# A change to a kernel

A Trainium2 kernel in Tile for eight cores. Each change is traced through the code before it is run; then its result is given, and at the end why.

## The inputs

From the reference program:

~~~python
kernel_name = 'mk_xattn_ffn_d1_seqx_r4_37f202'
~~~

The reference program's inputs, by name, type and shape, before any split over the cores:

~~~text
x: bfloat16 [8, 112, 256]
ctx_1024: bfloat16 [8, 375, 256]
L0_ffn_gate_w: bfloat16 [256, 8]
L0_ffn_w1: bfloat16 [8, 256, 1024]
L0_ffn_b1: bfloat16 [8, 1024]
L0_ffn_w2: bfloat16 [8, 1024, 256]
L0_ffn_b2: bfloat16 [8, 256]
~~~

## The kernel

This version passes the check below.

~~~python
from concourse import mybir
from concourse.replica_groups import CoreAddress, get_dma_mask_from_physical, logical_to_physical_core_id
F32 = mybir.dt.float32
F16 = mybir.dt.float16
BF = mybir.dt.bfloat16
U32 = mybir.dt.uint32
I32 = mybir.dt.int32
ACTF = mybir.ActivationFunctionType
OP = mybir.AluOpType
AX = mybir.AxisListType
T, D, V, E, FF = 112, 256, 375, 8, 1024
NB, JB = 3, 16
CAP = NB * JB
NB2 = 4
MW = 2 * NB * JB + 2
VP, VJ = 125, 3
G = E + 1
EPS = 1e-5
NARM = 512
ALL8 = ("core_a", "core_b", "hbm")
def input_shard_spec():
    return {
        "x": (ALL8, None, None),
        "ctx_1024": (ALL8, None, None),
        "L0_ffn_w1": (ALL8, None, None),
        "L0_ffn_b1": (ALL8, None),
        "L0_ffn_w2": (ALL8, None, None),
        "L0_ffn_b2": (ALL8, None),
    }
def peer_masks(chip, node):
    phys = [logical_to_physical_core_id(8 * chip + r, node) for r in range(8)]
    return [get_dma_mask_from_physical(phys[r], phys[0]) for r in range(1, 8)]
def kernel(tc, ins, outs):
    nc = tc.nc
    x_in, ctx_in = ins["x"], ins["ctx_1024"]
    gw_in = ins["L0_ffn_gate_w"]
    w1_in, b1_in, w2_in, b2_in = (ins["L0_ffn_" + n] for n in ("w1", "b1", "w2", "b2"))
    out = outs[0]
    pe, dve, act, pool = nc.tensor, nc.vector, nc.scalar, nc.gpsimd
    with (
        tc.sbuf_pool(name="sb", bufs=1) as sb,
        tc.psum_pool(name="psH", bufs=3) as psH,
        tc.psum_pool(name="psY", bufs=3) as psY,
        tc.psum_pool(name="psC", bufs=1) as psC,
    ):
        recv = sb.tile([128, E, MW], BF, name="recv")
        recv_t = recv[:, :, :2 * CAP].rearrange("p r (k i j) -> p r k i j", k=2, i=NB)
        recv2 = sb.tile([128, E, 2, NB2, JB], BF, name="recv2")
        yr2 = sb.tile([128, NB2, D], BF, name="yrb")
        every2 = sb.tile([T, E, D], BF, name="every2")
        yr = [sb.tile([128, D], BF, name=f"yr{i}") for i in range(NB)]
        every = sb.tile([T, E, D], BF, name="every")
        shared = [recv[:], *[t[:] for t in yr], every[:], recv2[:], yr2[:], every2[:]]
        def dummies(n, cols=512):
            d_ps = psY.tile([128, 512], F32, name="d_ps", tag="y")
            for _ in range(n):
                pe.matmul(d_ps[:, :cols], lhsT=zeros[:, :128], rhs=zeros[:, :cols], start=True, stop=True)
        with (
            tc.collective(replica_groups=[list(range(8))], shared_outs=shared, sems=NB + 5) as cc,
            tc.manual_schedule(),
        ):
            ctx = sb.tile([VP, VJ, D], BF, name="ctx")
            nc.sync.dma_start(out=ctx[:], in_=ctx_in[0].rearrange("(p j) d -> p j d", j=VJ))
            x_sb = sb.tile([T, D], BF, name="x_sb")
            nc.scalar.dma_start(out=x_sb[:], in_=x_in[0])
            gw = sb.tile([128, 2, E], BF, name="gw")
            nc.sync.dma_start(out=gw[:], in_=gw_in[:, :].rearrange("(k p) e -> p k e", p=128))
            b1r = sb.tile([8, 128], BF, name="b1r")
            nc.sync.dma_start(out=b1r[:], in_=b1_in[0].rearrange("(c p) -> c p", p=128))
            b2r = sb.tile([1, D], BF, name="b2r")
            nc.sync.dma_start(out=b2r[:], in_=b2_in[:, :])
            w1 = sb.tile([128, 2, FF], BF, name="w1")
            nc.sync.dma_start(out=w1[:], in_=w1_in[0].rearrange("(k p) f -> p k f", p=128))
            w2 = sb.tile([128, 8, D], BF, name="w2")
            nc.sync.dma_start(out=w2[:], in_=w2_in[0].rearrange("(c p) d -> p c d", p=128))
            zeros = sb.tile([128, 512], BF, name="zeros")
            dve.memset(zeros[:], 0.0)
            avg = sb.tile([128, 128], BF, name="avg")
            dve.memset(avg[:], 1.0 / D)
            ident = sb.tile([128, 128], BF, name="ident")
            pool.memset(ident[:], 1.0)
            pool.affine_select(out=ident[:], in_=ident[:], compare_op=OP.is_equal, fill=0.0,
                               base=0, pattern=[[-1, 128]], channel_multiplier=1)
            identh = sb.tile([128, 128], F16, name="identh")
            dve.tensor_copy(out=identh[:], in_=ident[:])
            mhalf = sb.tile([T, 1], F32, name="mhalf")
            dve.memset(mhalf[:], -0.5)
            ones_h = sb.tile([1, 128], F16, name="ones_h")
            dve.memset(ones_h[:], 1.0)
            ones_t = sb.tile([T, 128], F16, name="ones_t")
            dve.memset(ones_t[:], 1.0)
            ones_b = sb.tile([1, 128], BF, name="ones_b")
            dve.memset(ones_b[:], 1.0)
            gch = sb.tile([128, 2, G], F16, name="gch")
            dve.memset(gch[:], 1.0 / D)
            gcl = sb.tile([128, 2, G], F16, name="gcl")
            dve.memset(gcl[:], 0.0)
            utri = sb.tile([T, T], F16, name="utri")
            pool.memset(utri[:], 1.0)
            pool.affine_select(out=utri[:], in_=utri[:], compare_op=OP.is_ge, fill=0.0,
                               base=0, pattern=[[1, T]], channel_multiplier=-1)
            iota_e = sb.tile([T, E], U32, name="iota_e")
            pool.iota(iota_e[:], pattern=[[1, E]], base=0, channel_multiplier=0)
            base_e = sb.tile([1, E], F16, name="base_e")
            pool.iota(base_e[:], pattern=[[128, E]], base=0, channel_multiplier=0,
                      allow_small_or_imprecise_dtypes=True)
            dummies(3)
            st1 = sb.tile([T, 6], F32, name="st1")
            dve.bn_stats(out=st1[:], in_=x_sb[:])
            mv1 = sb.tile([T, 2], F32, name="mv1")
            dve.bn_aggr(out=mv1[:], in_=st1[:])
            xch = sb.tile([T, D], F16, name="xch")
            dve.tensor_scalar(out=xch[:], in0=x_sb[:], scalar1=mv1[:, 0:1], scalar2=None, op0=OP.subtract)
            xcl = sb.tile([T, D], F16, name="xcl")
            dve.scalar_tensor_tensor(out=xcl[:], in0=x_sb[:], scalar=mv1[:, 0:1], in1=xch[:],
                                     op0=OP.subtract, op1=OP.subtract)
            nmx1 = sb.tile([T, 1], F32, name="nmx1")
            rs1 = sb.tile([T, 1], F32, name="rs1")
            pool.tensor_scalar(out=rs1[:], in0=mv1[:, 1:2], scalar1=EPS, scalar2=None, op0=OP.add)
            pool.tensor_tensor(out=rs1[:], in0=rs1[:], in1=mhalf[:], op=OP.pow)
            nrs1 = sb.tile([T, 1], F32, name="nrs1")
            pool.tensor_scalar(out=nrs1[:], in0=rs1[:], scalar1=-1.0, scalar2=None, op0=OP.mult)
            pool.tensor_scalar(out=nmx1[:], in0=mv1[:, 0:1], scalar1=-1.0, scalar2=None, op0=OP.mult)
            iota_s = sb.tile([T, NB, E, JB], F16, name="iota_s")
            pool.iota(iota_s[:], pattern=[[JB, NB], [128, E], [1, JB]], base=1, channel_multiplier=0,
                      allow_small_or_imprecise_dtypes=True)
            ctxT = sb.tile([128, 2, VJ, VP], BF, name="ctxT")
            cps = []
            for k in range(2):
                c_ps = psH.tile([128, VJ, 128], BF, name="c_ps", tag="h")
                for j in range(VJ):
                    pe.transpose(c_ps[:, j, :VP], ctx[:, j, k * 128:(k + 1) * 128], ident[:VP, :VP])
                cps.append(c_ps)
            xh_ps = psC.tile([128, 2, T], F16, name="xh_ps", tag="c0")
            for k in range(2):
                pe.transpose(xh_ps[:, k, :], xch[:, k * 128:(k + 1) * 128], identh[:T, :T])
            xl_ps = psC.tile([128, 2, T], F16, name="xl_ps", tag="c1")
            for k in range(2):
                pe.transpose(xl_ps[:, k, :], xcl[:, k * 128:(k + 1) * 128], identh[:T, :T])
            dve.tensor_copy(out=ctxT[:, 0, :, :], in_=cps[0][:, :, :VP])
            act.copy(out=ctxT[:, 1, :, :], in_=cps[1][:, :, :VP])
            xhT = sb.tile([128, 2, T], F16, name="xhT")
            dve.tensor_copy(out=xhT[:], in_=xh_ps[:])
            xlT = sb.tile([128, 2, T], F16, name="xlT")
            dve.tensor_copy(out=xlT[:], in_=xl_ps[:])
            s_ps = psH.tile([T, VJ, VP], F32, name="s_ps", tag="h")
            for n, (lhs, k) in enumerate(((xhT, 0), (xlT, 0), (xhT, 1), (xlT, 1))):
                pe.matmul(s_ps[:], lhsT=lhs[:, k, :], rhs=ctxT[:, k, :, :], start=(n == 0), stop=(n == 3))
            gm_ps = psY.tile([128, E], F32, name="gm_ps", tag="y")
            for k in range(2):
                pe.matmul(gm_ps[:], lhsT=avg[:], rhs=gw[:, k, :], start=(k == 0), stop=(k == 1))
            gc = sb.tile([128, 2, E], F32, name="gc")
            dve.tensor_tensor(out=gc[:], in0=gw[:], in1=gm_ps[:, None, :].broadcast_to([128, 2, E]), op=OP.subtract)
            dve.tensor_copy(out=gch[:, :, :E], in_=gc[:])
            dve.tensor_tensor(out=gcl[:, :, :E], in0=gc[:], in1=gch[:, :, :E], op=OP.subtract)
            cg_ps = psY.tile([VP, VJ, G], F32, name="cg_ps", tag="y")
            for j in range(VJ):
                for n, (g, k) in enumerate(((gch, 0), (gch, 1), (gcl, 0), (gcl, 1))):
                    pe.matmul(cg_ps[:, j, :], lhsT=ctxT[:, k, j, :], rhs=g[:, k, :], start=(n == 0), stop=(n == 3))
            xg_ps = psY.tile([T, E], F32, name="xg_ps", tag="y")
            terms = [(a, g, k) for a, g in ((xhT, gch), (xhT, gcl), (xlT, gch)) for k in range(2)]
            for n, (a, g, k) in enumerate(terms):
                pe.matmul(xg_ps[:], lhsT=a[:, k, :], rhs=g[:, k, :E], start=(n == 0), stop=(n == 5))
            nmx = sb.tile([T, 1], F32, name="nmx")
            junk = sb.tile([T, VJ, VP], BF, name="junk")
            dve.tensor_scalar(out=junk[:], in0=s_ps[:], scalar1=nrs1[:], scalar2=3.0e38,
                              op0=OP.mult, op1=OP.min, accum_out=nmx[:])
            prob = sb.tile([T, VJ, VP], F16, name="prob")
            ssum = sb.tile([T, 1], F32, name="ssum")
            act.activation(out=prob[:], in_=s_ps[:], func=ACTF.Exp, bias=nmx[:], scale=rs1[:], accum_out=ssum[:])
            cgh = sb.tile([VP, VJ, G], F16, name="cgh")
            dve.tensor_copy(out=cgh[:], in_=cg_ps[:])
            cgl = sb.tile([VP, VJ, G], F16, name="cgl")
            dve.tensor_tensor(out=cgl[:], in0=cg_ps[:], in1=cgh[:], op=OP.subtract)
            xl = sb.tile([T, G], F32, name="xl")
            dve.memset(xl[:, E:G], 0.0)
            dve.tensor_copy(out=xl[:, :E], in_=xg_ps[:])
            pT_ps = psC.tile([VP, VJ, T], F16, name="pT_ps", tag="c0")
            for j in range(VJ):
                pe.transpose(pT_ps[:, j, :], prob[:, j, :], identh[:T, :T])
            rsum = sb.tile([T, 1], F32, name="rsum")
            dve.reciprocal(out=rsum[:], in_=ssum[:])
            dgh = sb.tile([T, T], F16, name="dgh")
            dve.tensor_scalar(out=dgh[:], in0=identh[:T, :T], scalar1=ssum[:], scalar2=None, op0=OP.mult)
            pT = sb.tile([VP, VJ, T], F16, name="pT")
            dve.tensor_copy(out=pT[:], in_=pT_ps[:])
            u_ps = psY.tile([T, D], F32, name="u_ps", tag="y")
            pe.matmul(u_ps[:], lhsT=dgh[:], rhs=x_sb[:], start=True, stop=False)
            for j in range(VJ):
                pe.matmul(u_ps[:], lhsT=pT[:, j, :], rhs=ctx[:, j, :], start=False, stop=(j == VJ - 1))
            lp_ps = psC.tile([T, G], F32, name="lp_ps", tag="c1")
            for n, (g, j) in enumerate([(g, j) for g in (cgh, cgl) for j in range(VJ)]):
                pe.matmul(lp_ps[:], lhsT=pT[:, j, :], rhs=g[:, j, :], start=(n == 0), stop=(n == 5))
            lg = sb.tile([T, G], F32, name="lg")
            dve.scalar_tensor_tensor(out=lg[:], in0=lp_ps[:], scalar=rsum[:], in1=xl[:], op0=OP.mult, op1=OP.add)
            mx8 = sb.tile([T, 8], F32, name="mx8")
            dve.max(out=mx8[:], in_=lg[:, :E])
            d2 = sb.tile([T, 1], F32, name="d2")
            dve.tensor_scalar(out=d2[:], in0=lg[:, E:G], scalar1=lg[:, E:G], scalar2=EPS,
                              op0=OP.mult, op1=OP.subtract)
            m2 = sb.tile([T, 1], F32, name="m2")
            dve.tensor_tensor(out=m2[:], in0=lg[:, E:G], in1=mv1[:, 0:1], op=OP.add)
            ix8 = sb.tile([T, 8], U32, name="ix8")
            dve.max_index(out=ix8[:], in_max=mx8[:], in_values=lg[:, :E])
            oneh = sb.tile([T, E], F16, name="oneh")
            dve.tensor_tensor(out=oneh[:], in0=iota_e[:], in1=ix8[:, 0:1].broadcast_to([T, E]), op=OP.is_equal)
            pos_ps = psC.tile([T, E], F32, name="pos_ps", tag="c1")
            pe.matmul(pos_ps[:], lhsT=ones_h[:, :T], rhs=base_e[:], start=True, stop=False)
            pe.matmul(pos_ps[:], lhsT=utri[:], rhs=oneh[:], start=False, stop=True)
            cnt_ps = psC.tile([128, E], F32, name="cnt_ps", tag="c0")
            pe.matmul(cnt_ps[:], lhsT=ones_t[:], rhs=oneh[:], start=True, stop=True)
            sq = sb.tile([T, D], F32, name="sq")
            vs2 = sb.tile([T, 1], F32, name="vs2")
            act.activation(out=sq[:], in_=u_ps[:], func=ACTF.Square, bias=nmx1[:], scale=rsum[:], accum_out=vs2[:])
            v2 = sb.tile([T, 1], F32, name="v2")
            dve.tensor_scalar(out=v2[:], in0=vs2[:], scalar1=1.0 / D, scalar2=d2[:], op0=OP.mult, op1=OP.subtract)
            rs2 = sb.tile([T, 1], F32, name="rs2")
            pool.tensor_tensor(out=rs2[:], in0=v2[:], in1=mhalf[:], op=OP.pow)
            xc2 = sb.tile([T, D], F16, name="xc2")
            dve.tensor_scalar(out=xc2[:], in0=u_ps[:], scalar1=rsum[:], scalar2=m2[:], op0=OP.mult, op1=OP.subtract)
            x2 = sb.tile([T, D], F32, name="x2")
            act.activation(out=x2[:], in_=u_ps[:], func=ACTF.Copy, scale=rsum[:])
            junk8 = sb.tile([T, E], F32, name="junk8")
            slot = sb.tile([T, 1], F32, name="slot")
            dve.tensor_tensor_reduce(out=junk8[:], in0=pos_ps[:], in1=oneh[:], scale=1.0, scalar=0.0,
                                     op0=OP.mult, op1=OP.add, accum_out=slot[:])
            P = sb.tile([T, NB, E, JB], F16, name="P")
            msg = sb.tile([128, E, MW], BF, name="msg")
            msg_t = msg[:, :, :2 * CAP].rearrange("p r (k i j) -> p r k i j", k=2, i=NB)
            cnt8 = sb.tile([128, E], F32, name="cnt8")
            dve.max(out=cnt8[:], in_=cnt_ps[:])
            dve.tensor_copy(out=msg[:, :, 2 * CAP:], in_=cnt8[:, None, 0:1].broadcast_to([128, E, 2]))
            dve.tensor_scalar(out=P[:], in0=iota_s[:], scalar1=slot[:], scalar2=rs2[:], op0=OP.is_equal, op1=OP.mult)
            dummies(2)
            for k in range(2):
                g_ps = psH.tile([128, NB, E, JB], F32, name="g_ps", tag="h")
                pe.matmul(g_ps[:], lhsT=xc2[:, k * 128:(k + 1) * 128], rhs=P[:], start=True, stop=True)
                dst = msg_t[:, :, k, :, :].rearrange("p e i j -> p i e j")
                if k == 0:
                    dve.tensor_copy(out=dst, in_=g_ps[:])
                else:
                    act.copy(out=dst, in_=g_ps[:])
            cc.remote_dma_broadcast_einops(recv[:], msg[:], remote_sem=cc.sems[0], rearrange="R p S f -> S p R f")
            cc.wait_inc(cc.sems[0], 16, acquire=[recv[:]])
            nb = sb.tile([T, 1], F32, name="nb")
            dve.tensor_scalar(out=nb[:], in0=mx8[:, 0:1], scalar1=rs2[:], scalar2=-1.0, op0=OP.mult, op1=OP.mult)
            wsum = sb.tile([T, 1], F32, name="wsum")
            act.activation(out=junk8[:], in_=lg[:, :E], func=ACTF.Exp, bias=nb[:], scale=rs2[:], accum_out=wsum[:])
            b1T_ps = psC.tile([128, 8], BF, name="b1T_ps", tag="c1")
            pe.transpose(b1T_ps[:], b1r[:], ident[:8, :8])
            b1T = sb.tile([128, 8], F32, name="b1T")
            dve.tensor_copy(out=b1T[:], in_=b1T_ps[:])
            wt = sb.tile([T, 1], F32, name="wt")
            dve.tensor_tensor(out=wsum[:], in0=wsum[:], in1=rs2[:], op=OP.mult)
            dve.reciprocal(out=wt[:], in_=wsum[:])
            warm = sb.tile([T, 1], F32, name="warm")
            act.activation(out=warm[:], in_=rs2[:], func=ACTF.Gelu)
            y_ps = [psY.tile([128, D], F32, name=f"y_ps{i}", tag="y") for i in range(NB)]
            for i in range(NB):
                pe.matmul(y_ps[i][:], lhsT=ones_b[:], rhs=b2r[:], start=True, stop=False)
            PT = sb.tile([128, NB, T], F16, name="PT")
            pt_ps = psC.tile([128, NB, T], F16, name="pt_ps", tag="c0")
            for i in range(NB):
                pe.transpose(pt_ps[:, i, :], P[:, i, :, :], identh[:T, :T])
            dve.tensor_copy(out=PT[:], in_=pt_ps[:])
            most = sb.tile([1, E], F32, name="most")
            dve.tensor_copy(out=most[:], in_=recv[0:1, :, 2 * CAP])
            dve.max(out=most[:], in_=most[:])
            most_i = sb.tile([1, 1], I32, name="most_i")
            dve.tensor_copy(out=most_i[:], in_=most[:, 0:1])
            hT = [sb.tile([128, NB, 128], BF, name=f"hT{c}") for c in range(8)]
            def up(c):
                h_ps = psH.tile([128, NB, E, JB], F32, name="h_ps", tag="h")
                for k in range(2):
                    pe.matmul(h_ps[:], lhsT=w1[:, k, c * 128:(c + 1) * 128],
                              rhs=recv_t[:, :, k, :, :].rearrange("p r i j -> p i r j"),
                              start=(k == 0), stop=(k == 1))
                act.activation(out=hT[c][:], in_=h_ps[:].rearrange("p i r j -> p i (r j)"),
                               func=ACTF.Gelu, bias=b1T[:, c:c + 1], scale=1.0)
            def down(c):
                for i in range(NB):
                    pe.matmul(y_ps[i][:], lhsT=hT[c][:, i, :], rhs=w2[:, c, :], start=False, stop=(c == 7))
            for c in range(8):
                up(c)
                if c >= 2:
                    down(c - 2)
            down(6)
            down(7)
            yb = [sb.tile([128, D], BF, name=f"yb{i}") for i in range(NB)]
            for i in range(NB):
                if i == 1:
                    act.copy(out=yb[i][:], in_=y_ps[i][:])
                else:
                    dve.tensor_copy(out=yb[i][:], in_=y_ps[i][:])
                cc.remote_dma_broadcast_einops(yr[i][:], yb[i][:], remote_sem=cc.sems[1 + i],
                                               rearrange="R (S a) f -> S (R a) f")
                cc.wait_inc(cc.sems[1 + i], 16, acquire=[yr[i][:]])
            o_ps = psC.tile([T, D], F32, name="o_ps", tag="c1")
            for i in range(NB):
                pe.matmul(o_ps[:], lhsT=PT[:, i, :], rhs=yr[i][:], start=(i == 0), stop=(i == NB - 1))
            res = sb.tile([T, D], BF, name="res")
            dve.scalar_tensor_tensor(out=res[:], in0=o_ps[:], scalar=wt[:], in1=x2[:], op0=OP.mult, op1=OP.add)
            total = sum(bin(m).count("1") for m in peer_masks(0, 0))
            for arm in tc.SwitchCoreId([mybir.EngineType.Pool, mybir.EngineType.SP], n=NARM):
                rank = arm.logical % 8
                if rank == 0:
                    cc.wait_inc(cc.sems[NB + 1], total, acquire=[every[:]])
                    nc.sync.dma_start(out=out[0], in_=res[:])
                    nc.sync.dma_start(out=out[1:, :, :].rearrange("r p f -> p r f"), in_=every[:, 1:, :])
                else:
                    phys = logical_to_physical_core_id(arm.logical - rank, arm.node_id_4)
                    to = CoreAddress.from_physical(phys)
                    cc.remote_dma(every[:, rank, :], res[:], remote_sem=cc.sems[NB + 1], pid=to.pnc,
                                  routing_id=to.rid, dma_engine_mask=get_dma_mask_from_physical(arm.pa.phys, phys))
            over = nc.values_load(most_i[0:1, 0:1])
            with tc.If(over > CAP):
                base = sb.tile([T, D], F32, name="base")
                dve.scalar_tensor_tensor(out=base[:], in0=o_ps[:], scalar=wt[:], in1=x2[:], op0=OP.mult, op1=OP.add)
                iota2 = sb.tile([T, NB2, E, JB], F16, name="iota2")
                pool.iota(iota2[:], pattern=[[JB, NB2], [128, E], [1, JB]], base=CAP + 1, channel_multiplier=0,
                          allow_small_or_imprecise_dtypes=True)
                P2 = sb.tile([T, NB2, E, JB], F16, name="P2")
                dve.tensor_scalar(out=P2[:], in0=iota2[:], scalar1=slot[:], scalar2=rs2[:],
                                  op0=OP.is_equal, op1=OP.mult)
                msg2 = sb.tile([128, E, 2, NB2, JB], BF, name="msg2")
                for k in range(2):
                    g_ps = psH.tile([128, NB2, E, JB], F32, name="g2_ps", tag="h")
                    pe.matmul(g_ps[:], lhsT=xc2[:, k * 128:(k + 1) * 128], rhs=P2[:], start=True, stop=True)
                    dve.tensor_copy(out=msg2[:, :, k, :, :].rearrange("p e i j -> p i e j"), in_=g_ps[:])
                cc.remote_dma_broadcast_einops(recv2[:].rearrange("p r k i j -> p r (k i j)"),
                                               msg2[:].rearrange("p s k i j -> p s (k i j)"),
                                               remote_sem=cc.sems[NB + 2], rearrange="R p S f -> S p R f")
                cc.wait_inc(cc.sems[NB + 2], 16, acquire=[recv2[:]])
                PT2 = sb.tile([128, NB2, T], F16, name="PT2")
                pt_ps = psC.tile([128, NB2, T], F16, name="pt2_ps", tag="c0")
                for i in range(NB2):
                    pe.transpose(pt_ps[:, i, :], P2[:, i, :, :], identh[:T, :T])
                dve.tensor_copy(out=PT2[:], in_=pt_ps[:])
                y2_ps = [psY.tile([128, 2, D], F32, name=f"y2_ps{i}", tag="y") for i in range(2)]
                hT2 = [sb.tile([128, NB2, 128], BF, name=f"hTb{c}") for c in range(8)]
                for c in range(8):
                    h_ps = psH.tile([128, NB2, E, JB], F32, name="h2_ps", tag="h")
                    for k in range(2):
                        pe.matmul(h_ps[:], lhsT=w1[:, k, c * 128:(c + 1) * 128],
                                  rhs=recv2[:, :, k, :, :].rearrange("p r i j -> p i r j"),
                                  start=(k == 0), stop=(k == 1))
                    act.activation(out=hT2[c][:], in_=h_ps[:].rearrange("p i r j -> p i (r j)"),
                                   func=ACTF.Gelu, bias=b1T[:, c:c + 1], scale=1.0)
                for i in range(NB2):
                    pe.matmul(y2_ps[i // 2][:, i % 2, :], lhsT=ones_b[:], rhs=b2r[:], start=True, stop=False)
                    for c in range(8):
                        pe.matmul(y2_ps[i // 2][:, i % 2, :], lhsT=hT2[c][:, i, :], rhs=w2[:, c, :],
                                  start=False, stop=(c == 7))
                yb2 = sb.tile([128, NB2, D], BF, name="yb2")
                for i in range(2):
                    dve.tensor_copy(out=yb2[:, 2 * i:2 * i + 2, :], in_=y2_ps[i][:])
                cc.remote_dma_broadcast_einops(yr2[:].rearrange("p i d -> p (i d)"),
                                               yb2[:].rearrange("p i d -> p (i d)"), remote_sem=cc.sems[NB + 3],
                                               rearrange="R (S a) f -> S (R a) f")
                cc.wait_inc(cc.sems[NB + 3], 16, acquire=[yr2[:]])
                o2_ps = psY.tile([T, D], F32, name="o2_ps", tag="y")
                for i in range(NB2):
                    pe.matmul(o2_ps[:], lhsT=PT2[:, i, :], rhs=yr2[:, i, :], start=(i == 0), stop=(i == NB2 - 1))
                res2 = sb.tile([T, D], BF, name="res2")
                dve.scalar_tensor_tensor(out=res2[:], in0=o2_ps[:], scalar=wt[:], in1=base[:],
                                         op0=OP.mult, op1=OP.add)
                cc.remote_dma_broadcast_einops(every2[:], res2[:], remote_sem=cc.sems[NB + 4],
                                               repeat="R p f -> S p R f")
                cc.wait_inc(cc.sems[NB + 4], 16, acquire=[every2[:]])
                nc.sync.dma_start(out=out[:, :, :].rearrange("r p f -> p r f"), in_=every2[:])
~~~

## The check

Each version is built for the chip and then run in the instruction-level simulator with its race detector on. The run must end, and the outputs must be finite and agree with the reference within bounds. A version can fail by a data race, a semaphore race, a deadlock, NaN or inf, wrong values, a read of memory that it has not written, or a refusal by the build. The simulator fills memory that was never written with NaN and refuses most reads of bytes that still belong to an earlier tile. Tile gives a tile its slot at its first write; tiles of one tag take their slots in the order in which the code first writes them, while other ready work may be reordered; a deadlock over slots is found when the kernel is built.

## Change 1, to the kernel above

~~~diff
--- before.py
+++ after.py
@@ -51,18 +51,18 @@
         yr = [sb.tile([128, D], BF, name=f"yr{i}") for i in range(NB)]
         every = sb.tile([T, E, D], BF, name="every")
         shared = [recv[:], *[t[:] for t in yr], every[:], recv2[:], yr2[:], every2[:]]
-        def dummies(n, cols=512):
-            d_ps = psY.tile([128, 512], F32, name="d_ps", tag="y")
+        def dummies(n, ps=psY, cols=512):
+            d_ps = ps.tile([128, 512], F32, name="d_ps", tag="y" if ps is psY else "h")
             for _ in range(n):
                 pe.matmul(d_ps[:, :cols], lhsT=zeros[:, :128], rhs=zeros[:, :cols], start=True, stop=True)
         with (
             tc.collective(replica_groups=[list(range(8))], shared_outs=shared, sems=NB + 5) as cc,
             tc.manual_schedule(),
         ):
+            x_sb = sb.tile([T, D], BF, name="x_sb")
+            nc.sync.dma_start(out=x_sb[:], in_=x_in[0])
             ctx = sb.tile([VP, VJ, D], BF, name="ctx")
-            nc.sync.dma_start(out=ctx[:], in_=ctx_in[0].rearrange("(p j) d -> p j d", j=VJ))
-            x_sb = sb.tile([T, D], BF, name="x_sb")
-            nc.scalar.dma_start(out=x_sb[:], in_=x_in[0])
+            nc.scalar.dma_start(out=ctx[:], in_=ctx_in[0].rearrange("(p j) d -> p j d", j=VJ))
             gw = sb.tile([128, 2, E], BF, name="gw")
             nc.sync.dma_start(out=gw[:], in_=gw_in[:, :].rearrange("(k p) e -> p k e", p=128))
             b1r = sb.tile([8, 128], BF, name="b1r")
@@ -85,16 +85,19 @@
             dve.tensor_copy(out=identh[:], in_=ident[:])
             mhalf = sb.tile([T, 1], F32, name="mhalf")
             dve.memset(mhalf[:], -0.5)
+            one = sb.tile([T, 1], F32, name="one")
+            dve.memset(one[:], 1.0)
+            warm = sb.tile([T, 1], F32, name="warm")
+            act.activation(out=warm[:], in_=one[:], func=ACTF.Ln)
             ones_h = sb.tile([1, 128], F16, name="ones_h")
             dve.memset(ones_h[:], 1.0)
             ones_t = sb.tile([T, 128], F16, name="ones_t")
             dve.memset(ones_t[:], 1.0)
             ones_b = sb.tile([1, 128], BF, name="ones_b")
             dve.memset(ones_b[:], 1.0)
-            gch = sb.tile([128, 2, G], F16, name="gch")
-            dve.memset(gch[:], 1.0 / D)
-            gcl = sb.tile([128, 2, G], F16, name="gcl")
-            dve.memset(gcl[:], 0.0)
+            gg = sb.tile([128, 2, 2, G], F16, name="gg")
+            dve.memset(gg[:, :, 0, E:G], 1.0 / D)
+            dve.memset(gg[:, :, 1, E:G], 0.0)
             utri = sb.tile([T, T], F16, name="utri")
             pool.memset(utri[:], 1.0)
             pool.affine_select(out=utri[:], in_=utri[:], compare_op=OP.is_ge, fill=0.0,
@@ -104,7 +107,7 @@
             base_e = sb.tile([1, E], F16, name="base_e")
             pool.iota(base_e[:], pattern=[[128, E]], base=0, channel_multiplier=0,
                       allow_small_or_imprecise_dtypes=True)
-            dummies(3)
+            dummies(5)
             st1 = sb.tile([T, 6], F32, name="st1")
             dve.bn_stats(out=st1[:], in_=x_sb[:])
             mv1 = sb.tile([T, 2], F32, name="mv1")
@@ -134,6 +137,9 @@
             xh_ps = psC.tile([128, 2, T], F16, name="xh_ps", tag="c0")
             for k in range(2):
                 pe.transpose(xh_ps[:, k, :], xch[:, k * 128:(k + 1) * 128], identh[:T, :T])
+            gm_ps = psY.tile([128, E], F32, name="gm_ps", tag="y")
+            for k in range(2):
+                pe.matmul(gm_ps[:], lhsT=avg[:], rhs=gw[:, k, :], start=(k == 0), stop=(k == 1))
             xl_ps = psC.tile([128, 2, T], F16, name="xl_ps", tag="c1")
             for k in range(2):
                 pe.transpose(xl_ps[:, k, :], xcl[:, k * 128:(k + 1) * 128], identh[:T, :T])
@@ -142,25 +148,24 @@
             xhT = sb.tile([128, 2, T], F16, name="xhT")
             dve.tensor_copy(out=xhT[:], in_=xh_ps[:])
             xlT = sb.tile([128, 2, T], F16, name="xlT")
-            dve.tensor_copy(out=xlT[:], in_=xl_ps[:])
+            act.copy(out=xlT[:], in_=xl_ps[:])
             s_ps = psH.tile([T, VJ, VP], F32, name="s_ps", tag="h")
-            for n, (lhs, k) in enumerate(((xhT, 0), (xlT, 0), (xhT, 1), (xlT, 1))):
+            for n, (lhs, k) in enumerate(((xhT, 0), (xhT, 1), (xlT, 0), (xlT, 1))):
                 pe.matmul(s_ps[:], lhsT=lhs[:, k, :], rhs=ctxT[:, k, :, :], start=(n == 0), stop=(n == 3))
-            gm_ps = psY.tile([128, E], F32, name="gm_ps", tag="y")
-            for k in range(2):
-                pe.matmul(gm_ps[:], lhsT=avg[:], rhs=gw[:, k, :], start=(k == 0), stop=(k == 1))
             gc = sb.tile([128, 2, E], F32, name="gc")
             dve.tensor_tensor(out=gc[:], in0=gw[:], in1=gm_ps[:, None, :].broadcast_to([128, 2, E]), op=OP.subtract)
-            dve.tensor_copy(out=gch[:, :, :E], in_=gc[:])
-            dve.tensor_tensor(out=gcl[:, :, :E], in0=gc[:], in1=gch[:, :, :E], op=OP.subtract)
-            cg_ps = psY.tile([VP, VJ, G], F32, name="cg_ps", tag="y")
+            dve.tensor_copy(out=gg[:, :, 0, :E], in_=gc[:])
+            dve.tensor_tensor(out=gg[:, :, 1, :E], in0=gc[:], in1=gg[:, :, 0, :E], op=OP.subtract)
+            cg_ps = psY.tile([VP, VJ, 2, G], F32, name="cg_ps", tag="y")
             for j in range(VJ):
-                for n, (g, k) in enumerate(((gch, 0), (gch, 1), (gcl, 0), (gcl, 1))):
-                    pe.matmul(cg_ps[:, j, :], lhsT=ctxT[:, k, j, :], rhs=g[:, k, :], start=(n == 0), stop=(n == 3))
-            xg_ps = psY.tile([T, E], F32, name="xg_ps", tag="y")
-            terms = [(a, g, k) for a, g in ((xhT, gch), (xhT, gcl), (xlT, gch)) for k in range(2)]
-            for n, (a, g, k) in enumerate(terms):
-                pe.matmul(xg_ps[:], lhsT=a[:, k, :], rhs=g[:, k, :E], start=(n == 0), stop=(n == 5))
+                for k in range(2):
+                    pe.matmul(cg_ps[:, j, :, :], lhsT=ctxT[:, k, j, :], rhs=gg[:, k, :, :], start=(k == 0), stop=(k == 1))
+            xg_ps = psY.tile([T, 2, G], F32, name="xg_ps", tag="y")
+            for k in range(2):
+                pe.matmul(xg_ps[:], lhsT=xhT[:, k, :], rhs=gg[:, k, :, :], start=(k == 0), stop=False)
+            for k in range(2):
+                pe.matmul(xg_ps[:, 0, :], lhsT=xlT[:, k, :], rhs=gg[:, k, 0, :], start=False, stop=(k == 1))
+            dummies(3, psH)
             nmx = sb.tile([T, 1], F32, name="nmx")
             junk = sb.tile([T, VJ, VP], BF, name="junk")
             dve.tensor_scalar(out=junk[:], in0=s_ps[:], scalar1=nrs1[:], scalar2=3.0e38,
@@ -168,13 +173,14 @@
             prob = sb.tile([T, VJ, VP], F16, name="prob")
             ssum = sb.tile([T, 1], F32, name="ssum")
             act.activation(out=prob[:], in_=s_ps[:], func=ACTF.Exp, bias=nmx[:], scale=rs1[:], accum_out=ssum[:])
+            cg = sb.tile([VP, VJ, G], F32, name="cg")
+            dve.tensor_reduce(out=cg[:], in_=cg_ps[:].rearrange("p j h g -> p j g h"), op=OP.add, axis=AX.X)
             cgh = sb.tile([VP, VJ, G], F16, name="cgh")
-            dve.tensor_copy(out=cgh[:], in_=cg_ps[:])
+            dve.tensor_copy(out=cgh[:], in_=cg[:])
             cgl = sb.tile([VP, VJ, G], F16, name="cgl")
-            dve.tensor_tensor(out=cgl[:], in0=cg_ps[:], in1=cgh[:], op=OP.subtract)
+            dve.tensor_tensor(out=cgl[:], in0=cg[:], in1=cgh[:], op=OP.subtract)
             xl = sb.tile([T, G], F32, name="xl")
-            dve.memset(xl[:, E:G], 0.0)
-            dve.tensor_copy(out=xl[:, :E], in_=xg_ps[:])
+            dve.tensor_reduce(out=xl[:], in_=xg_ps[:].rearrange("p h g -> p g h"), op=OP.add, axis=AX.X)
             pT_ps = psC.tile([VP, VJ, T], F16, name="pT_ps", tag="c0")
             for j in range(VJ):
                 pe.transpose(pT_ps[:, j, :], prob[:, j, :], identh[:T, :T])
@@ -184,54 +190,55 @@
             dve.tensor_scalar(out=dgh[:], in0=identh[:T, :T], scalar1=ssum[:], scalar2=None, op0=OP.mult)
             pT = sb.tile([VP, VJ, T], F16, name="pT")
             dve.tensor_copy(out=pT[:], in_=pT_ps[:])
+            lp_ps = psC.tile([T, G], F32, name="lp_ps", tag="c1")
+            for n, (g, j) in enumerate([(g, j) for g in (cgh, cgl) for j in range(VJ)]):
+                pe.matmul(lp_ps[:], lhsT=pT[:, j, :], rhs=g[:, j, :], start=(n == 0), stop=(n == 5))
             u_ps = psY.tile([T, D], F32, name="u_ps", tag="y")
             pe.matmul(u_ps[:], lhsT=dgh[:], rhs=x_sb[:], start=True, stop=False)
             for j in range(VJ):
                 pe.matmul(u_ps[:], lhsT=pT[:, j, :], rhs=ctx[:, j, :], start=False, stop=(j == VJ - 1))
-            lp_ps = psC.tile([T, G], F32, name="lp_ps", tag="c1")
-            for n, (g, j) in enumerate([(g, j) for g in (cgh, cgl) for j in range(VJ)]):
-                pe.matmul(lp_ps[:], lhsT=pT[:, j, :], rhs=g[:, j, :], start=(n == 0), stop=(n == 5))
             lg = sb.tile([T, G], F32, name="lg")
             dve.scalar_tensor_tensor(out=lg[:], in0=lp_ps[:], scalar=rsum[:], in1=xl[:], op0=OP.mult, op1=OP.add)
             mx8 = sb.tile([T, 8], F32, name="mx8")
             dve.max(out=mx8[:], in_=lg[:, :E])
             d2 = sb.tile([T, 1], F32, name="d2")
-            dve.tensor_scalar(out=d2[:], in0=lg[:, E:G], scalar1=lg[:, E:G], scalar2=EPS,
-                              op0=OP.mult, op1=OP.subtract)
+            dve.tensor_scalar(out=d2[:], in0=lg[:, E:G], scalar1=lg[:, E:G], scalar2=-1.0, op0=OP.mult, op1=OP.mult)
+            ix8 = sb.tile([T, 8], U32, name="ix8")
+            dve.max_index(out=ix8[:], in_max=mx8[:], in_values=lg[:, :E])
+            nd2 = sb.tile([T, 1], F32, name="nd2")
+            dve.tensor_scalar(out=nd2[:], in0=d2[:], scalar1=EPS, scalar2=None, op0=OP.add)
+            oneh = sb.tile([T, E], F16, name="oneh")
+            dve.tensor_tensor(out=oneh[:], in0=iota_e[:], in1=ix8[:, 0:1].broadcast_to([T, E]), op=OP.is_equal)
             m2 = sb.tile([T, 1], F32, name="m2")
             dve.tensor_tensor(out=m2[:], in0=lg[:, E:G], in1=mv1[:, 0:1], op=OP.add)
-            ix8 = sb.tile([T, 8], U32, name="ix8")
-            dve.max_index(out=ix8[:], in_max=mx8[:], in_values=lg[:, :E])
-            oneh = sb.tile([T, E], F16, name="oneh")
-            dve.tensor_tensor(out=oneh[:], in0=iota_e[:], in1=ix8[:, 0:1].broadcast_to([T, E]), op=OP.is_equal)
-            pos_ps = psC.tile([T, E], F32, name="pos_ps", tag="c1")
+            pos_ps = psC.tile([T, E], F32, name="pos_ps", tag="c0")
             pe.matmul(pos_ps[:], lhsT=ones_h[:, :T], rhs=base_e[:], start=True, stop=False)
             pe.matmul(pos_ps[:], lhsT=utri[:], rhs=oneh[:], start=False, stop=True)
-            cnt_ps = psC.tile([128, E], F32, name="cnt_ps", tag="c0")
+            cnt_ps = psC.tile([128, E], F32, name="cnt_ps", tag="c1")
             pe.matmul(cnt_ps[:], lhsT=ones_t[:], rhs=oneh[:], start=True, stop=True)
             sq = sb.tile([T, D], F32, name="sq")
             vs2 = sb.tile([T, 1], F32, name="vs2")
             act.activation(out=sq[:], in_=u_ps[:], func=ACTF.Square, bias=nmx1[:], scale=rsum[:], accum_out=vs2[:])
-            v2 = sb.tile([T, 1], F32, name="v2")
-            dve.tensor_scalar(out=v2[:], in0=vs2[:], scalar1=1.0 / D, scalar2=d2[:], op0=OP.mult, op1=OP.subtract)
+            x2 = sb.tile([T, D], F32, name="x2")
+            dve.tensor_scalar(out=x2[:], in0=u_ps[:], scalar1=rsum[:], scalar2=None, op0=OP.mult)
+            lnv = sb.tile([T, 1], F32, name="lnv")
+            act.activation(out=lnv[:], in_=vs2[:], func=ACTF.Ln, bias=nd2[:], scale=1.0 / D)
             rs2 = sb.tile([T, 1], F32, name="rs2")
-            pool.tensor_tensor(out=rs2[:], in0=v2[:], in1=mhalf[:], op=OP.pow)
-            xc2 = sb.tile([T, D], F16, name="xc2")
-            dve.tensor_scalar(out=xc2[:], in0=u_ps[:], scalar1=rsum[:], scalar2=m2[:], op0=OP.mult, op1=OP.subtract)
-            x2 = sb.tile([T, D], F32, name="x2")
-            act.activation(out=x2[:], in_=u_ps[:], func=ACTF.Copy, scale=rsum[:])
+            act.activation(out=rs2[:], in_=lnv[:], func=ACTF.Exp, scale=-0.5)
             junk8 = sb.tile([T, E], F32, name="junk8")
             slot = sb.tile([T, 1], F32, name="slot")
             dve.tensor_tensor_reduce(out=junk8[:], in0=pos_ps[:], in1=oneh[:], scale=1.0, scalar=0.0,
                                      op0=OP.mult, op1=OP.add, accum_out=slot[:])
             P = sb.tile([T, NB, E, JB], F16, name="P")
+            dve.tensor_scalar(out=P[:], in0=iota_s[:], scalar1=slot[:], scalar2=None, op0=OP.is_equal)
+            xc2 = sb.tile([T, D], F16, name="xc2")
+            dve.tensor_scalar(out=xc2[:], in0=x2[:], scalar1=m2[:], scalar2=rs2[:], op0=OP.subtract, op1=OP.mult)
             msg = sb.tile([128, E, MW], BF, name="msg")
             msg_t = msg[:, :, :2 * CAP].rearrange("p r (k i j) -> p r k i j", k=2, i=NB)
             cnt8 = sb.tile([128, E], F32, name="cnt8")
             dve.max(out=cnt8[:], in_=cnt_ps[:])
             dve.tensor_copy(out=msg[:, :, 2 * CAP:], in_=cnt8[:, None, 0:1].broadcast_to([128, E, 2]))
-            dve.tensor_scalar(out=P[:], in0=iota_s[:], scalar1=slot[:], scalar2=rs2[:], op0=OP.is_equal, op1=OP.mult)
-            dummies(2)
+            dummies(3, psH)
             for k in range(2):
                 g_ps = psH.tile([128, NB, E, JB], F32, name="g_ps", tag="h")
                 pe.matmul(g_ps[:], lhsT=xc2[:, k * 128:(k + 1) * 128], rhs=P[:], start=True, stop=True)
@@ -251,9 +258,7 @@
             b1T = sb.tile([128, 8], F32, name="b1T")
             dve.tensor_copy(out=b1T[:], in_=b1T_ps[:])
             wt = sb.tile([T, 1], F32, name="wt")
-            dve.tensor_tensor(out=wsum[:], in0=wsum[:], in1=rs2[:], op=OP.mult)
             dve.reciprocal(out=wt[:], in_=wsum[:])
-            warm = sb.tile([T, 1], F32, name="warm")
             act.activation(out=warm[:], in_=rs2[:], func=ACTF.Gelu)
             y_ps = [psY.tile([128, D], F32, name=f"y_ps{i}", tag="y") for i in range(NB)]
             for i in range(NB):
@@ -320,8 +325,7 @@
                 pool.iota(iota2[:], pattern=[[JB, NB2], [128, E], [1, JB]], base=CAP + 1, channel_multiplier=0,
                           allow_small_or_imprecise_dtypes=True)
                 P2 = sb.tile([T, NB2, E, JB], F16, name="P2")
-                dve.tensor_scalar(out=P2[:], in0=iota2[:], scalar1=slot[:], scalar2=rs2[:],
-                                  op0=OP.is_equal, op1=OP.mult)
+                dve.tensor_scalar(out=P2[:], in0=iota2[:], scalar1=slot[:], scalar2=None, op0=OP.is_equal)
                 msg2 = sb.tile([128, E, 2, NB2, JB], BF, name="msg2")
                 for k in range(2):
                     g_ps = psH.tile([128, NB2, E, JB], F32, name="g2_ps", tag="h")
~~~

### Trace

1. The diff, hunk by hunk.
- `dummies` gains `ps=psY`; its tile takes tag "y" or "h".
- `x_sb` load goes to the sync queue and `ctx` load to the scalar queue.
- New `one`; `warm` moves up and gets an `ACTF.Ln`.
- `gch`/`gcl` become `gg` [128, 2, 2, 9], with only column 8 memset.
- `dummies(5)` replaces `dummies(3)`.
- `gm_ps` (tag y) moves between the `xh_ps` and `xl_ps` transposes.
- `xlT` is copied on ScalarE; the `s_ps` matmuls are reordered.
- `cg_ps` becomes [125, 3, 2, 9], `xg_ps` [112, 2, 9]; `dummies(3, psH)` follows.
- `cg` and `xl` come from `tensor_reduce`.
- `lp_ps` (c1) moves before `u_ps` (y).
- `d2` changes sign, `nd2` is added, `pos_ps`/`cnt_ps` swap tags.
- `rs2` comes from Ln and Exp; `x2` moves to VectorE; `P` loses `rs2`; `xc2` gains it; `dummies(3, psH)`.
- The `wsum` product with `rs2` and the late `warm` tile go; `P2` loses `rs2`.

2. Tag y, three slots, in first-write order: `d_ps` slot 0, `gm_ps` slot 1, `cg_ps` slot 2, `xg_ps` slot 0 again, `u_ps` slot 1, then `y_ps0` slot 2, `y_ps1` slot 0, `y_ps2` slot 1. `xg_ps` follows the dummies, which nobody reads. `u_ps` needs `gc` to have read `gm_ps`; `gc` stands before `cg`. `y_ps0` needs the `cg` reduce, `y_ps1` the `xl` reduce, `y_ps2` needs `Square` and `x2`, all coded earlier. No cycle appears here.

3. Tag h: `c_ps` k=0 slot 0, k=1 slot 1, `s_ps` slot 2, first psH dummies slot 0, second slot 1, `g_ps` k=0 slot 2, k=1 slot 0. The first dummies need the VectorE `ctxT[:, 0]` copy, the second the ScalarE `ctxT[:, 1]` copy, and `g_ps` k=0 needs `junk` and `prob` to have read `s_ps`. All come earlier on their queues. The dummy tile is [128, 512] F32, 2048 bytes, one bank. Banks total 3 + 3 + 2 = 8 as before.

4. Tags c0 and c1 have one slot each. c0: `xh_ps`, `pT_ps`, `pos_ps`, `pt_ps`. c1: `xl_ps`, `lp_ps`, `cnt_ps`, `b1T_ps`, `o_ps`. Does the swap put a writer ahead of a reader it needs? `pos_ps` needs the `pT` copy, which precedes `lg`. `cnt_ps` needs `lg` to have read `lp_ps`; `lg` precedes `oneh`, which `cnt_ps` waits for anyway. `pt_ps` needs the `slot` reduction and `b1T_ps` needs `cnt8`; both are VectorE work coded before the message goes out. The order holds.

5. Queue cycles among engines. TensorE: xh transposes, gm (needs only `avg` and the `gw` DMA), xl transposes, s, cg, xg, dummies, pT transposes, lp, u, pos, cnt. VectorE makes `cg`, `cgh`, `cgl`, `xl`, `rsum`, `dgh`, `pT` in turn; `rsum` waits for `ssum` from ScalarE, which waits for `nmx`, earlier on VectorE. `x2` waits for u, and u needs `dgh` and `pT`, both earlier. `xc2` waits for `rs2`; ScalarE there needs `vs2` from `u_ps` and `nd2`, earlier on VectorE. Nothing waits on something queued behind itself.

6. Who writes `gg`? `dve.memset(gg[:, :, 0, E:G], 1.0 / D)` and the h=1 memset fill column 8; `gg[:, :, 0, :E]` and `gg[:, :, 1, :E]` fill columns 0 to 7. All 2 x 2 x 9 elements exist before `gg[:, k, :, :]` is read. VectorE converts to F16 on write, and `gc` minus the F16 half gives the low half as before.

7. `cg_ps` for j=0: columns 0 to 17, k=0 start, k=1 adds. j=1: columns 18 to 35, its start clears the bank's bits; j=0 is finished and the Trainium skill's PSUM page says only bits, not data, are cleared. j=2 ends at column 53. The reduce over h adds ctx·high and ctx·low, the same four products as before. Every element of the read is written.

8. `xg_ps`: k=0 starts over all 18 columns, k=1 adds with `stop=False`, then `xg_ps[:, 0, :]` adds xlT twice. Does the narrower tail overwrite? The first matmul set the bits of all 18 columns on the written quadrants, and no start intervenes, so the tail accumulates. No matmul with `stop=True` writes columns 9 to 17; on the chip, the same skill page states, `last_mm` behaves as 0x0, so there their data is complete when VectorE reads it.

9. `xl[:, 8]` was zero. Now it is the mean of `xch` plus the mean of `xcl`, that is of x minus its own mean, near zero to rounding. It enters `lg[:, E]`, which feeds `d2` and `m2`; adding the residual is arithmetically consistent. The h=1 share of column 8 is zero.

10. The reduces: `cg` reads "p j g h", three free dims of one PSUM operand, into F32 SBUF; `xl` likewise. VectorE may read PSUM at any element-aligned address. Output is F32, so no low-precision accumulation arises. `cgl` now takes two SBUF inputs, both from partition 0.

11. Variance. Before: `vs2/D - (m*m - EPS)`. Now `d2 = lg*lg*(-1)`, `nd2 = d2 + EPS`, and Ln takes `vs2 * 1/D + nd2`: the same value, positive for non-constant rows. Exp at scale -0.5 gives its inverse root. ScalarE error is tens to hundreds of ULP, about 1e-5, below the BF16 steps of the message. Early `Ln` reads `one`, memset first; its result is unused.

12. Where did `rs2` go? Before, `P` carried it, so messages were normalised, and `PT` carried it too, hence `wt = 1/(wsum*rs2)`. Now `xc2 = (x2 - m2) * rs2`, `P` is 0/1, messages are identical in meaning, `PT` is 0/1 and `wt = 1/wsum`. The overflow arm uses the same `xc2`, a 0/1 `P2`, `PT2` and `wt`. `nb` and the gate Exp still scale `lg` by `rs2`. All uses balance.

13. Bank sharing: `u_ps` is read by `Square` on ScalarE and `x2` on VectorE with no data link. Tile serialises a same-bank pair from two engines, which closes it. `xlT` on ScalarE reads `xl_ps` in c1, while VectorE reads c0. `warm` is written by ScalarE twice, on one engine, and never read.

14. Removed names: `v2`, `gch`, `gcl` have no remaining reader. `mhalf` still serves `rs1`. The load swap keeps shapes; each consumer waits on its tile's own DMA. Semaphore indices and message layouts are untouched.

15. Weighing: slots, queue order, coverage and algebra all close. The riskiest new access is the partial `xg_ps[:, 0, :]` accumulation, whose `stop=True` matmul does not write columns 9 to 17; on the chip it is closed by `start=(k == 0)` over the whole tile and the inert `last_mm`. The forecast is a pass, with small doubt about the Ln/Exp precision and that stop flag.

Verdict before the run: it passes the check (chance of passing: 85 in 100).

### Result

The version passed the check.

## Why change 1 passed

A near version was refused by the build:

~~~text
ValueError: I-295 (InstTensorScalarPtr): ins[0], tensor 'u_ps_267', is in PSUM, which the Pool engine (nc.gpsimd) cannot read or write, and the compiler refuses it. Issue this instruction on nc.vector or nc.scalar, or give it a tensor in SBUF
~~~

From that version to this one:

~~~diff
--- before.py
+++ after.py
@@ -221,5 +221,5 @@
             act.activation(out=sq[:], in_=u_ps[:], func=ACTF.Square, bias=nmx1[:], scale=rsum[:], accum_out=vs2[:])
             x2 = sb.tile([T, D], F32, name="x2")
-            pool.tensor_scalar(out=x2[:], in0=u_ps[:], scalar1=rsum[:], scalar2=None, op0=OP.mult)
+            dve.tensor_scalar(out=x2[:], in0=u_ps[:], scalar1=rsum[:], scalar2=None, op0=OP.mult)
             lnv = sb.tile([T, 1], F32, name="lnv")
             act.activation(out=lnv[:], in_=vs2[:], func=ACTF.Ln, bias=nd2[:], scale=1.0 / D)
~~~

The easiest place to break was the residual line, which this change moves from ScalarE to another engine. Before, `act.activation(out=x2[:], in_=u_ps[:], func=ACTF.Copy, scale=rsum[:])` read `u_ps`, a tile of `psY`, which is a PSUM pool. The change issues `dve.tensor_scalar(out=x2[:], in0=u_ps[:], scalar1=rsum[:], scalar2=None, op0=OP.mult)`, and VectorE may read PSUM.

The near version differs in that one word: `pool.tensor_scalar(...)` on the same `in0=u_ps[:]`. Its message names exactly this operand: `ins[0]`, tensor `u_ps_267`, "is in PSUM, which the Pool engine (nc.gpsimd) cannot read or write". The rule stands in the message, and the Trainium skill's PSUM page says the same: GpSimd has no access to PSUM at all.

The Pool instructions that remain, such as `rs1`, `nrs1` and `nmx1`, take SBUF tiles only. The other new PSUM readers are the two `tensor_reduce` lines on VectorE and `act.copy(out=xlT[:], in_=xl_ps[:])` on ScalarE, both allowed.

The arithmetic also closes: `rs2` moves from `P` and `P2` into `xc2`, and the product of `wsum` with `rs2` is dropped to match.

The trace in hindsight. The forecast was right. The near version's fault is the engine of `x2`; step 1 noted "`x2` moves to VectorE" and step 13 its `u_ps` read, but no step tested that engine's legality; step 10 stated the VectorE PSUM-read rule only for the reduces. Step 2 holds when its slots are recounted (d, gm, cg, xg, u, y0, y1, y2 in slots 0, 1, 2, 0, 1, 2, 0, 1). The counts of steps 7 and 8 and the sign in step 11 hold too: 54 columns, 18 columns, and the sign of `nd2`. The pass settles the doubts on Ln/Exp precision and that stop flag for the simulator; on a chip, not run.

To carry over. When a change moves an elementwise instruction between engines, check the memory of every operand: one that reads a PSUM tile may never go to GpSimd.
